# A change to a kernel

A Trainium2 kernel in raw Bass. Each change is traced through the code before it is run; then its result is given, and at the end why.

## The inputs

The reference program's inputs, by name, type and shape:

~~~text
x: float32 [8, 64, 256]
ctx_1024: float32 [8, 1601, 256]
L0_xattn_Wq: float32 [256, 256]
L0_xattn_bq: float32 [256]
L0_xattn_Wk: float32 [256, 256]
L0_xattn_bk: float32 [256]
L0_xattn_Wv: float32 [256, 256]
L0_xattn_bv: float32 [256]
L0_xattn_Wo: float32 [256, 256]
L0_xattn_bo: float32 [256]
L0_attn_Wq: float32 [256, 256]
L0_attn_bq: float32 [256]
L0_attn_Wl: float32 [256, 64]
L0_attn_bl: float32 [64]
L0_attn_Wk: float32 [64, 256]
L0_attn_bk: float32 [256]
L0_attn_Wv: float32 [64, 256]
L0_attn_bv: float32 [256]
L0_attn_Wo: float32 [256, 256]
L0_attn_bo: float32 [256]
L0_ffn_gate_w: bfloat16 [32, 256]
L0_ffn_bias: float32 [32]
L0_ffn_W1: bfloat16 [32, 256, 128]
L0_ffn_W3: bfloat16 [32, 256, 128]
L0_ffn_W2: bfloat16 [32, 128, 256]
L0_ffn_sw1: bfloat16 [128, 256]
L0_ffn_sw3: bfloat16 [128, 256]
L0_ffn_sw2: bfloat16 [256, 128]
L1_xattn_Wq: float32 [256, 256]
L1_xattn_Wkv: float32 [256, 32]
L1_xattn_Wo: float32 [256, 256]
L1_attn_Wqkv: float32 [768, 256]
L1_attn_bqkv: float32 [768]
L1_attn_Wout: float32 [256, 256]
L1_attn_bout: float32 [256]
L1_attn_gamma: float32 [256]
L1_attn_beta: float32 [256]
L1_ffn_Wg: float32 [256, 8]
L1_ffn_bg: float32 [8]
L1_ffn_W1: float32 [8, 256, 1024]
L1_ffn_b1: float32 [8, 1024]
L1_ffn_W2: float32 [8, 1024, 256]
L1_ffn_b2: float32 [8, 256]
~~~

## The kernel

This version passes the check below. Parts that the changes do not touch are left out, as marked.

~~~python
import concourse.bass as bass
from concourse import mybir
from contextlib import ExitStack
F32 = mybir.dt.float32
BF16 = mybir.dt.bfloat16
F16 = mybir.dt.float16
U32 = mybir.dt.uint32
I32 = mybir.dt.int32
ALU = mybir.AluOpType
ACT = mybir.ActivationFunctionType
AX = mybir.AxisListType
P = 128
NB, T, D = 8, 64, 256
TOK = NB * T
TT = TOK // P
C = D // P
H, HD = 16, 16
SCALE = HD ** -0.5
NEG = -3.0e38
EPS = 1e-5
S = 1601
KT_N = -(-S // P)
SP = KT_N * P
K_LAST = S - (KT_N - 1) * P
NPART = 6
KQ = NPART * HD
KQ2 = KQ + 2
NH, HS = 2 * NB, 7
REM0 = 3 * 512
REM = S - REM0
REM_AT = REM + REM % 2
CH = 13
E0, E0T, I0, K0, CAP = 32, 33, 128, 4, 256
E1, DH = 8, 1024
XS = 64.0
MORE = TOK // P - 1
NBLK = E1 + MORE
HC = DH // P
WSLOTS = 4
W_COLS = {"0x": 0, "0a": 4 * D, "1x": 6 * D + 64, "1a": 8 * D + 96, "g": 12 * D + 96}
W_TOTAL = 12 * D + 96 + E1
BC = {n: 2 * i for i, n in enumerate(["0x_q", "0x_k", "0x_v", "0a_q", "0a_k", "0a_v", "1a_q", "1a_k", "1a_v"])}
BC_L = 18
BR = {n: D * i for i, n in enumerate(["0x_o", "0a_o", "1a_o", "gamma", "beta"])}
BR_E, BR_G, BR_TOTAL = 5 * D, 5 * D + E0, 5 * D + E0 + E1
CF = {"ident": 0, "vmask": 128, "iota": 132, "blk": 260, "power": 276}
CF_TOTAL = 280
CB = {"ident": 0, "mask": 128, "upper": 640, "ones": 768}
CB_TOTAL = 896
def build(nc, a, out, scratch_x, scratch_y, scratch_g):
    with ExitStack() as ctx:
        def sb(name, shape, dt=F32):
            return ctx.enter_context(nc.sbuf_tensor(name, shape, dt))
        def sem(name):
            return ctx.enter_context(nc.semaphore(name))
        cf = sb("const_f32", [P, CF_TOTAL])
        cb = sb("const_bf16", [P, CB_TOTAL], BF16)
        wall = sb("attn_weights", [P, C, W_TOTAL])
        wkv_sb = sb("context_kv_weights", [P, C, 32])
        wkv_l = sb("latent_kv_weights", [64, 2 * D])
        bcol = sb("bias_columns", [P, 20])
        brow = sb("bias_rows", [P, BR_TOTAL])
        gate_w = sb("gate_weights", [P, C, E0], BF16)
        x = sb("x", [P, TT, D])
        xn = sb("xn", [P, TT, D])
        xb = sb("x_plus_bias", [P, TT, D])
        xnT = sb("xnT", [P, C, TOK])
        srcT = sb("ctx64T", [P, C, TOK])
        yT = sb("yT", [P, C, TOK])
        stats = sb("ln_stats", [P, TT, 6])
        mv = sb("ln_mean_var", [P, TT, 2])
        rstd = sb("ln_rstd", [P, TT, 1])
        zero_f = sb("zeros", [P, D])
        gelu_warm = sb("gelu_warm", [P, 1])
        kT = sb("ctx_kT", [P, NB, SP], BF16)
        v_ctx = sb("ctx_v", [P, NB, KT_N, 32])
        R1 = sb("region1", [P, 11008])
        ctx_ring = [R1[:, i * C * SP:(i + 1) * C * SP].rearrange("p (c s) -> p c s", c=C) for i in range(3)]
        HALF = C * DH
        halves = [R1[:, i * HALF:(i + 1) * HALF] for i in range(5)] + [
            kT[:].rearrange("p b s -> p (b s)").bitcast(F32)[:, i * HALF:(i + 1) * HALF] for i in range(3)]
        w1_s = [halves[2 * i].rearrange("p (c n) -> p c n", c=C) for i in range(WSLOTS)]
        w2_s = [halves[2 * i + 1].rearrange("p (k n) -> p k n", k=HC) for i in range(WSLOTS)]
        v_flat = v_ctx[:].rearrange("p b t n -> p (b t n)")
        b2_s = v_flat[:, 0:NBLK * D].rearrange("p (j n) -> p j n", j=NBLK)
        b1_s = v_flat[:, NBLK * D:NBLK * D + NBLK * HC].rearrange("p (j k) -> p j k", j=NBLK)
        R2 = sb("region2", [P, 15200])
        used = [0]
        def r2(n, dt=F32):
            at = used[0]
            used[0] += n
            assert used[0] <= 15200
            ap = R2[:, at:at + n]
            return ap if dt == F32 else ap.bitcast(dt)
        used[0] = C * TOK + C * 4 * TOK + NB * 8 * 34
        kvT_sb = [r2(512) for _ in range(2)]
# ... lines 97 to 112 left out
        qf = r2(TT * D).rearrange("p (a n) -> p a n", n=HD)
        q_r1 = r2(TT * D).rearrange("p (a n) -> p a n", n=HD)
        Qs = r2(TT * H * KQ // 2, BF16).rearrange("p (a n) -> p a n", n=KQ)
        QT = r2(TT * H * P // 2, BF16).rearrange("p (b h q) -> p b h q", b=NB, h=H)
        NP_ = 4
        probs = [r2(1024) for _ in range(NP_)]
        mp = [r2(16).rearrange("p (q c) -> p q c", c=4) for _ in range(2)]
        nm = r2(4)
        NM = [r2(4, BF16).rearrange("p (q c) -> p q c", c=2) for _ in range(2)]
# ... lines 122 to 166 left out
        ps = ctx.enter_context(nc.psum_tensor("ps", [P, 8, 512], F32))
        def bank(i, n=512):
            return ps[:, i, 0:n]
# ... lines 170 to 172 left out
        ident_b = cb[:, 0:128]
        mask_b = cb[:, CB["mask"]:CB["mask"] + 512]
        upper_b = cb[:, CB["upper"]:CB["upper"] + 128]
        ones_b = cb[:, CB["ones"]:CB["ones"] + 128]
        def w(key, at, n):
            o = W_COLS[key] + at
            return lambda c, lo=0, k=n: wall[:, c, o + lo:o + lo + k]
        def chunks_by(u):
            return min(CH * NH, CH + 3 * (u + 1), 20 + -(-CH * (u + 1) // HS))
        QUERY_TURNS = {(g, 5): (1 + g // 2, g % 2) for g in range(2 * TT - 2)}
        def key_tiles(s):
            return [k for k in (2 * s, 2 * s + 1) if k < KT_N]
        def sems(prefix, names):
            return {n: sem(f"{prefix}_{n}") for n in names.split()}
        const_in = sem("const_in")
        wall_in = sem("wall_in")
        wall_late_in = sem("wall_late_in")
        wkv_in = sem("wkv_in")
        misc_in = sem("misc_in")
        ctx_in = [sem(f"ctx_in{i}") for i in range(3)]
        prep = sem("prep")
        var_ready = sem("var_ready")
        rstd_ready = sem("rstd_ready")
        dve_chain = [sem("dve_chain"), 0]
        pool_chain = [sem("pool_chain"), 0]
        kv = sems("kv", "proj turn_sb turned raw split dup keys_ps keys_lo keys_hi vals")
        ATT = "ln xt_ps xt bk q_ps k_ps v_ps lat_ps lat qe ke ve v0 xb sc z ex pt_ps pt pv y yt_ps yt o_ps x"
        PER_STAGE = {"ln": TT, "xt_ps": 2, "xt": 2, "bk": 1, "q_ps": 2, "k_ps": 2, "v_ps": NB, "lat_ps": 0, "lat": 0,
                     "qe": 2, "ke": 8, "ve": 4, "v0": 1, "xb": 1, "sc": TT, "z": TT, "ex": TT, "pt_ps": TT, "pt": 2 * TT,
                     "pv": TT, "y": TT, "yt_ps": 2, "yt": 2, "o_ps": TT, "x": TT}
        att = sems("attn", ATT)
        st = {n: {**att, "stage": i} for i, n in enumerate(("0x", "0a", "1a"))}
        st["0x"]["front"] = 6
        def base(s, name):
            return s["stage"] * PER_STAGE[name] if "stage" in s else 0
        mq = sems("mq", "ln xt_ps xt q_ps qf qs qdup qt_ps qt a_ps a_max nm row_ps row s_ps exp pv o o_ps y y_ps yt out_ps x")
        m0 = sems("m0", "ln xt_ps xt x_hi x_lo log_ps sig mask pos_ps gate gt_ps gt up_a up_b silu t g r hi mid lo down x gates_out")
        gb_in = [sem(f"gb_in{i}") for i in range(4)]
        w0_in = [sem(f"w0_in{i}") for i in range(4)]
        m1 = sems("m1", "zero zeroed ln xt_ps xt log_ps mask pos_ps slot sent h_ps act y_ps y back out xg_ps xgt")
        w1_in = [sem(f"w1_in{i}") for i in range(WSLOTS)]
        w2_in = [sem(f"w2_in{i}") for i in range(WSLOTS)]
        bias_in = sem("bias_in")
        more_bias_in = sem("more_bias_in")
        stored = sem("stored")
        XG = [(0, 1), (1, 5), (5, NBLK)]
        xg_in = [sem(f"xg_in{i}") for i in range(len(XG))]
        out_done = sem("out_done")
        def link(eng, chain, ins):
            chain[1] += 1
            ins.then_inc(chain[0], 1)
            eng.wait_ge(chain[0], chain[1])
        def bc(ap, shape):
            return ap.to_broadcast(shape)
        CFG = {"0x": (True, "0x_q", "0x_k", "0x_v", "0x_o", srcT),
               "0a": (False, "0a_q", "0a_k", "0a_v", "0a_o", xnT),
               "1a": (True, "1a_q", "1a_k", "1a_v", "1a_o", xnT)}
        block = ctx.enter_context(nc.Block())
        @block.sync
        def _(sp):
# ... lines 233 to 245 left out
            sp.wait_ge(kv["proj"], NB)
            sp.wait_ge(m0["ln"], TT)
            for n in range(4):
                sp.dma_start(w0[n], a["moe0"][n]).then_inc(w0_in[n], 16)
# ... lines 250 to 259 left out
            def expert(j):
                return j if j < E1 else sp.value_load(f_bi[0:1, j - E1:j - E1 + 1], min_val=0, max_val=E1 - 1)
            def load_w1(j):
                sp.dma_start(w1_s[j % WSLOTS], w1_v[bass.ds(expert(j), 1)].rearrange("e p c n -> p (e c) n")).then_inc(w1_in[j % WSLOTS], 16)
            def load_w2(j):
                sp.dma_start(w2_s[j % WSLOTS], w2_v[bass.ds(expert(j), 1)].rearrange("e p k n -> p (e k) n")).then_inc(w2_in[j % WSLOTS], 16)
            def store(lo_, hi_):
                sp.wait_ge(m1["y"], hi_)
                sp.dma_start(scratch_y[lo_ * P:hi_ * P, :].rearrange("(j p) n -> p j n", p=P), y_f[:, lo_:hi_, :]).then_inc(stored, 16)
# ... lines 269 to 273 left out
            load_w1(2)
            sp.wait_ge(mq["pv"], NH * HS)
            sp.dma_start(b1_s[:, 0:E1, :], a["b1"]).then_inc(bias_in, 16)
            sp.dma_start(b2_s[:, 0:E1, :].rearrange("p j n -> p (j n)"), a["b2row"].partition_broadcast(P)).then_inc(bias_in, 16)
# ... lines 278 to 285 left out
            for j in range(WSLOTS, NBLK):
                sp.wait_ge(m1["h_ps"], 2 * (j - WSLOTS + 1))
                load_w1(j)
                sp.wait_ge(m1["y_ps"], j - WSLOTS + 1)
                load_w2(j)
                if j == 7:
# ... lines 292 to 299 left out
        def _(pool):
            def lk(ins):
                link(pool, pool_chain, ins)
            for i in range(3):
                pool.memset(ctx_ring[i][:, :, S:SP], 0.0).then_inc(prep, 1)
            for i in range(2):
                pool.memset(Ks[i][:, :, KQ:KQ2], 1.0).then_inc(prep, 1)
            lk(pool.memset(v_ctx[:], 0.0))
            lk(pool.memset(v_ctx[:, :, :, 16:17], 1.0))
# ... lines 309 to 313 left out
            def context_tile(b):
                pool.wait_ge(kv["raw"], b + 1)
                pool.tensor_copy(v_ctx[:, b, :, 0:16], kvs[b % 2][:, :, 16:32]).then_inc(kv["vals"], 1)
                k6 = Ks[b % 2][:, :, 0:KQ].rearrange("p t (g d) -> p t g d", d=HD)
                pool.wait_ge(kv["split"], b + 1)
                pool.tensor_copy(k6[:, :, 2], k6[:, :, 0])
                pool.tensor_copy(k6[:, :, 4], k6[:, :, 0])
                pool.tensor_copy(k6[:, :, 5], k6[:, :, 1]).then_inc(kv["dup"], 3)
            roots = [0]
            def root(lo_=0, hi_=TT):
                roots[0] += 1
                pool.wait_ge(var_ready, roots[0])
                lk(pool.tensor_scalar(rstd[:, lo_:hi_], mv[:, lo_:hi_, 1:2], EPS, None, ALU.add))
                pool.tensor_tensor(rstd[:, lo_:hi_], rstd[:, lo_:hi_], cf[:, CF["power"]:CF["power"] + hi_ - lo_].unsqueeze(2), ALU.pow).then_inc(rstd_ready, 1)
            def attn(n, clear):
# ... lines 329 to 336 left out
                root()
                pool.wait_ge(s["ln"], base(s, "ln") + TT)
                pool.tensor_tensor(xb[:], src_x[:], bc(brow[:, o:o + D].unsqueeze(1), [P, TT, D]),
                                   ALU.add).then_inc(s["xb"], 1)
                if n == "1a":
                    root()
            context_tile(0)
            pool.wait_ge(misc_in, 16 * 6)
            pool.wait_ge(const_in, 32)
            attn("0x", False)
            for b in range(1, NB):
                context_tile(b)
            attn("0a", False)
            root()
            pool.wait_ge(m0["ln"], TT)
            for n in range(E0T):
                pool.wait_ge(m0["hi"], n + 1)
                if n >= 2:
                    pool.wait_ge(m0["lo"], n - 1)
                pool.tensor_tensor(hr[n % 2], t2[n % 2], hp[n % 4][0], ALU.subtract).then_inc(m0["r"], 1)
            root(0, 1)
            root(1, TT)
            for t in range(TT):
                a_ = slice(t * H, (t + 1) * H)
                Qg = Qs[:, a_, :].rearrange("p a (g d) -> p a g d", d=HD)
                pool.wait_ge(mq["qf"], t + 1)
                if t:
                    lk(pool.tensor_tensor(q_r1[:, a_, :], qf[:, a_, :], Qg[:, :, 0], ALU.subtract))
                    pool.tensor_copy(Qg[:, :, 1], Qg[:, :, 0])
                    lk(pool.tensor_copy(Qg[:, :, 2], q_r1[:, a_, :]))
                    pool.tensor_tensor(Qg[:, :, 4], q_r1[:, a_, :], Qg[:, :, 2], ALU.subtract)
                    pool.tensor_copy(Qg[:, :, 3], Qg[:, :, 0])
                else:
                    pool.tensor_copy(Qg[:, :, 1], Qg[:, :, 0])
                    pool.tensor_copy(Qg[:, :, 3], Qg[:, :, 0])
                    pool.wait_ge(mq["qs"], 1)
                pool.tensor_copy(Qg[:, :, 5], Qg[:, :, 2]).then_inc(mq["qdup"], 1)
            pool.wait_ge(mq["x"], TT)
            attn("1a", True)
            root()
            pool.wait_ge(m1["ln"], TT)
            pool.wait_ge(m1["zeroed"], 16)
            pool.wait_ge(m1["slot"], 2)
            for t in range(TT):
                pool.indirect_dma_start(
                    out=scratch_x[:, :], out_offset=bass.IndirectOffsetOnAxis(ap=f_si[:, t:t + 1], axis=0),
                    in_=xn[:, t, :], in_offset=None).then_inc(m1["sent"], 16)
            pool.wait_ge(stored, 16 * 4)
            for t in range(TT):
                pool.indirect_dma_start(
                    out=y_back[:, t, :], out_offset=None,
                    in_=scratch_y[:, :], in_offset=bass.IndirectOffsetOnAxis(ap=f_si[:, t:t + 1], axis=0)
                ).then_inc(m1["back"], 16)
        @block.scalar
        def _(act):
# ... lines 392 to 399 left out
            def kv_projected(b):
                act.wait_ge(kv["proj"], b + 1)
                if b >= 2:
                    act.wait_ge(kv["turned"], b - 1)
                act.activation(kvT_sb[b % 2][0:96, :], ps[0:96, b % 2, :], ACT.Copy)
                act.activation(kvT_sb[b % 2][96:128, 0:P], ps[96:128, b % 2, 0:P], ACT.Copy).then_inc(kv["turn_sb"], 2)
            def kv_turned(b):
                act.wait_ge(kv["turned"], b + 1)
                if b >= 2:
                    act.wait_ge(kv["vals"], b - 1)
                    act.wait_ge(kv["split"], b - 1)
                src = ps[:, 2 + b % 2, :].rearrange("p (u g n) -> p g u n", u=4, g=4)
                act.activation(kvs[b % 2][:, 0:12, :].rearrange("p (g u) n -> p g u n", g=3), src[:, 0:3], ACT.Copy)
                act.activation(kvs[b % 2][:, 12, :], src[:, 3, 0], ACT.Copy).then_inc(kv["raw"], 1)
            def keys_turned(b):
                act.wait_ge(kv["keys_ps"], b + 1)
                act.activation(kT[0:KQ2, b, 0:1024], ps[0:KQ2, 4, :].bitcast(BF16), ACT.Copy).then_inc(kv["keys_lo"], 1)
            def turned_x(s):
                act.wait_ge(s["xt_ps"], base(s, "xt_ps") + 1)
                act.activation(xnT[:, 0, :], bank(s.get("front", 0)), ACT.Copy).then_inc(s["xt"], 1)
            def attn_front(n):
                masked, qb, kb, vb, ob, src = CFG[n]
# ... lines 422 to 428 left out
                for m in range(C):
                    act.wait_ge(s["q_ps"], base(s, "q_ps") + m + 1)
                    act.activation(q_T[:, m, :], bank((f or 2) + m), ACT.Identity,
                                   bias=bcol[:, BC[qb] + m:BC[qb] + m + 1]).then_inc(s["qe"], 1)
# ... lines 433 to 440 left out
                if n != "0a":
                    act.wait_ge(s["v0"], 2 if s["stage"] == 0 else 4)
                for xh in range(2):
                    act.activation(v_sm[64 * xh:64 * xh + 64, 0:4, :, 16 * xh:16 * xh + 16],
                                   ps[64 * xh:64 * xh + 64, 6, :].rearrange("p (b j d) -> p b j d", b=4, j=8),
                                   ACT.Copy).then_inc(s["ve"], 1)
                yield
            def attn_back(n):
                masked, qb, kb, vb, ob, src = CFG[n]
                s = st[n]
                for i in range(TT + 1):
                    if i < TT:
                        act.wait_ge(s["z"], base(s, "z") + i + 1)
                        act.activation(z[i % 2], z[i % 2], ACT.Exp, scale=SCALE).then_inc(s["ex"], 1)
                    if i >= 1:
                        t = i - 1
                        act.wait_ge(s["pt_ps"], base(s, "pt_ps") + t + 1)
                        if t >= 2:
                            act.wait_ge(s["pv"], base(s, "pv") + t - 1)
                        act.activation(pT[t % 2][:, 0:4, :], bank(4).rearrange("p (j q) -> p j q", j=4), ACT.Copy).then_inc(s["pt"], 1)
                for c in range(C):
                    act.wait_ge(s["yt_ps"], base(s, "yt_ps") + c + 1)
                    act.activation(yT[:, c, :], bank(c), ACT.Identity,
                                   bias=bcol[:, BC[vb] + c:BC[vb] + c + 1]).then_inc(s["yt"], 1)
            def attn(n):
                for _ in attn_front(n):
                    pass
                attn_back(n)
# ... lines 469 to 482 left out
            turned_x(m0)
            act.wait_ge(m0["xt"], 2)
            act.activation(xp[0], xnT[:], ACT.Copy, scale=XS).then_inc(m0["x_hi"], 1)
            act.wait_ge(m0["log_ps"], 1)
            act.activation(g_sc, bank(4, TT * E0).rearrange("p (t e) -> p t e", e=E0), ACT.Exp, scale=-1.0 / XS).then_inc(m0["sig"], 1)
            def mid(n):
                act.wait_ge(m0["r"], n + 1)
                act.activation(hp[n % 4][1], hr[n % 2], ACT.Copy).then_inc(m0["mid"], 1)
            for n in range(E0T):
                act.wait_ge(m0["up_a"], n + 1)
                if n >= 2:
                    act.wait_ge(m0["t"], n - 1)
                act.activation(sa[n % 2], bank(n % 2), ACT.Silu, scale=1.0 / XS).then_inc(m0["silu"], 1)
                if n == 0:
                    act.wait_ge(m0["gt_ps"], 1)
                    act.activation(gT[0:E0, :], ps[0:E0, 5, :], ACT.Copy).then_inc(m0["gt"], 1)
                if n >= 1:
                    mid(n - 1)
                act.wait_ge(m0["g"], n + 1)
                if n >= 4:
                    act.wait_ge(m0["down"], n - 3)
                act.activation(hp[n % 4][0], t2[n % 2], ACT.Copy).then_inc(m0["hi"], 1)
            mid(E0T - 1)
            act.wait_ge(mq["xt_ps"], 1)
            act.activation(xnT[:, :, 0:P], ps[:, 6, 0:256].rearrange("p (c q) -> p c q", c=C), ACT.Copy).then_inc(mq["xt"], 1)
            def scaled_queries(t):
                act.wait_ge(mq["q_ps"], t + 1)
                q_ps = bank((7, 6, 7, 0)[t], D).rearrange("p (h d) -> p h d", h=H)
                act.mul(qf[:, t * H:(t + 1) * H, :], q_ps, SCALE)
                act.mul(Qs[:, t * H:(t + 1) * H, 0:HD], q_ps, SCALE).then_inc(mq["qf"], 1)
            def queries_turned(t, h8, at):
                act.wait_ge(mq["qt_ps"], 2 * t + h8 + 1)
                act.activation(QT[0:KQ, 2 * t:2 * t + 2, 8 * h8:8 * h8 + 8, :].rearrange("p b h q -> p h b q"),
                               ps[0:KQ, at, :].bitcast(BF16).rearrange("p (h b q) -> p h b q", h=8, b=2), ACT.Copy).then_inc(mq["qt"], 1)
            scaled_queries(0)
            for c in range(C):
                act.wait_ge(mq["xt_ps"], 2 + c)
                act.activation(xnT[:, c, P:TOK], bank(c, TOK - P), ACT.Copy).then_inc(mq["xt"], 1)
            queries_turned(0, 0, 2)
            queries_turned(0, 1, 3)
            for t in range(1, TT):
                scaled_queries(t)
            def row(g):
                act.wait_ge(mq["row_ps"], g + 1)
                act.activation(QT[KQ:KQ2, g // 2, 8 * (g % 2):8 * (g % 2) + 8, :],
                               ps[KQ:KQ2, 6, :].rearrange("p (h q) -> p h q", h=8), ACT.Copy).then_inc(mq["row"], 1)
            def sums_out(g):
                act.wait_ge(mq["pv"], HS * (g + 1))
                if g >= 2:
                    act.wait_ge(mq["o_ps"], g - 1)
                act.activation(oT[g % 2], bank(7, P), ACT.Copy).then_inc(mq["o"], 1)
            def y_out(b):
                act.wait_ge(mq["y_ps"], b + 1)
                act.activation(yT[:, :, b * T:(b + 1) * T], ps[:, 6, 256:384].rearrange("p (x q) -> p x q", x=2), ACT.Copy).then_inc(mq["yt"], 1)
            row(0)
            for g in range(NH):
                for s_ in range(HS):
                    u = g * HS + s_
                    n_keys = len(key_tiles(s_))
                    act.wait_ge(mq["s_ps"], u + 1)
                    if u >= NP_:
                        act.wait_ge(mq["pv"], u - NP_ + 1)
                    pr = 2 * (u % 2)
                    act.activation(probs[u % NP_][:, 0:512 * n_keys],
                                   ps[:, pr:pr + n_keys, :].rearrange("p b n -> p (b n)"), ACT.Exp).then_inc(mq["exp"], 1)
                    if s_ == 0 and g >= 1:
                        sums_out(g - 1)
# ... lines 550 to 565 left out
            for j in range(NBLK):
                if j == E1:
                    act.wait_ge(more_bias_in, 32 * MORE)
                if j >= 2:
                    act.wait_ge(m1["y_ps"], j - 1)
                for hh in range(2):
                    act.wait_ge(m1["h_ps"], 2 * j + hh + 1)
# ... lines 573 to 577 left out
        def _(dve):
            def lk(ins):
                link(dve, dve_chain, ins)
            dve.wait_ge(prep, 5)
            def split_keys(b):
                kf = kvs[b % 2][:, :, 0:16]
                k6 = Ks[b % 2][:, :, 0:KQ].rearrange("p t (g d) -> p t g d", d=HD)
                dve.wait_ge(kv["raw"], b + 1)
                if b >= 2:
                    dve.wait_ge(kv["keys_ps"], b - 1)
                lk(dve.tensor_copy(k6[:, :, 0], kf))
                lk(dve.tensor_tensor(k_r1, kf, k6[:, :, 0], ALU.subtract))
                lk(dve.tensor_copy(k6[:, :, 1], k_r1))
                dve.tensor_tensor(k6[:, :, 3], k_r1, k6[:, :, 1], ALU.subtract).then_inc(kv["split"], 1)
            def keys_turned(b):
                dve.wait_ge(kv["keys_ps"], b + 1)
                dve.tensor_copy(kT[0:KQ2, b, 1024:SP], ps[0:KQ2, 5, :].bitcast(BF16)[:, 0:SP - 1024]).then_inc(kv["keys_hi"], 1)
            variances = [0]
            def measure(src, lo_=0, hi_=TT):
                for t in range(lo_, hi_):
                    ins = dve.bn_stats(stats[:, t, :], src[:, t, :])
                lk(ins)
                for t in range(lo_, hi_):
                    ins = dve.bn_aggr(mv[:, t, :], stats[:, t, :])
                variances[0] += 1
                ins.then_inc(var_ready, 1)
                return variances[0]
            def scale(src, dst, done, n, lo_=0, hi_=TT):
                dve.wait_ge(rstd_ready, n)
                for t in range(lo_, hi_):
                    ins = dve.tensor_scalar(dst[:, t, :], src[:, t, :], mv[:, t, 0:1], rstd[:, t, :], ALU.subtract, ALU.mult)
                    if done is not None:
                        ins.then_inc(done, 1)
                if done is None:
                    lk(ins)
            def normalise(src, dst, done):
                scale(src, dst, done, measure(src))
            def turned_x(s):
                dve.wait_ge(s["xt_ps"], base(s, "xt_ps") + 2)
                dve.tensor_copy(xnT[:, 1, :], bank(s.get("front", 0) + 1)).then_inc(s["xt"], 1)
            def attn_front(n):
                masked, qb, kb, vb, ob, src = CFG[n]
# ... lines 620 to 628 left out
                for v in range(4):
                    dve.tensor_scalar(k_Tm[:, 0, v, :], bank(f or 4), bcol[:, BC[kb]:BC[kb] + 1], vmask[:, v:v + 1],
                                      ALU.add, ALU.mult).then_inc(s["ke"], 1)
                yield
                dve.wait_ge(s["v_ps"], base(s, "v_ps") + 8)
                if n != "0a":
                    dve.wait_ge(s["v0"], 2 if s["stage"] == 0 else 4)
                for xh in range(2):
                    dve.tensor_copy(v_sm[64 * xh:64 * xh + 64, 4:8, :, 16 * xh:16 * xh + 16],
                                    ps[64 * xh:64 * xh + 64, 7, :].rearrange("p (b j d) -> p b j d", b=4, j=8)).then_inc(s["ve"], 1)
                yield
            def attn_back(n):
                masked, qb, kb, vb, ob, src = CFG[n]
                s = st[n]
                for i in range(TT + 2):
                    if i < TT:
# ... lines 645 to 650 left out
                        dve.tensor_tensor(z[i % 2].rearrange("p (h k) -> p h k", k=T), sc,
                                          bc(mx[i % 2].unsqueeze(2), [P, 16, T]), ALU.subtract).then_inc(s["z"], 1)
                    if 1 <= i <= TT:
                        t = i - 1
                        dve.wait_ge(s["pt_ps"], base(s, "pt_ps") + t + 1)
                        if t >= 2:
                            dve.wait_ge(s["pv"], base(s, "pv") + t - 1)
                        dve.tensor_copy(pT[t % 2][:, 4:8, :], bank(5).rearrange("p (j q) -> p j q", j=4)).then_inc(s["pt"], 1)
                    if i >= 2:
                        t = i - 2
                        o = bank(6 + t % 2, 272).rearrange("p (j n) -> p j n", n=34)
                        dve.wait_ge(s["pv"], base(s, "pv") + t + 1)
                        lk(dve.reciprocal(rs[t % 2], o[:, :, 32:34]))
                        dve.tensor_tensor(y_sm[:, t, :].rearrange("p (j x d) -> p j x d", j=8, x=2),
                                          o[:, :, 0:32].rearrange("p j (x d) -> p j x d", x=2),
                                          bc(rs[t % 2].unsqueeze(3), [P, 8, 2, HD]), ALU.mult).then_inc(s["y"], 1)
                dve.wait_ge(s["xb"], base(s, "xb") + 1)
                for t in range(TT):
                    dve.wait_ge(s["o_ps"], base(s, "o_ps") + t + 1)
                    at = bank(2 + t, D)
                    if n != "1a":
                        dve.tensor_tensor(x[:, t, :], at, xb[:, t, :], ALU.add).then_inc(s["x"], 1)
                    else:
                        ins = dve.tensor_tensor(un[:, t, :], at, xb[:, t, :], ALU.add)
# ... lines 675 to 681 left out
            def after_stage(s):
                dve.wait_ge(s["x"], base(s, "x") + TT)
            def attn(n):
                for _ in attn_front(n):
                    pass
                attn_back(n)
# ... lines 688 to 707 left out
            dve.wait_ge(m0["x_hi"], 1)
            dve.scalar_tensor_tensor(out=xp[1], in0=xnT[:], scalar=XS, in1=xp[0], op0=ALU.mult, op1=ALU.subtract).then_inc(m0["x_lo"], 1)
            dve.wait_ge(m0["sig"], 1)
            lk(dve.tensor_scalar(g_sc, g_sc, 1.0, None, ALU.add))
# ... lines 712 to 732 left out
            dve.scalar_tensor_tensor(out=g_w, in0=ps[:, 4, 128:256].rearrange("p (t e) -> p t e", e=E0),
                                     scalar=float(CAP), in1=g_w, op0=ALU.is_lt, op1=ALU.mult).then_inc(m0["gate"], 1)
            def lo(n):
                dve.wait_ge(m0["mid"], n + 1)
                dve.tensor_tensor(hp[n % 4][2], hr[n % 2], hp[n % 4][1], ALU.subtract).then_inc(m0["lo"], 1)
            for n in range(E0T):
                dve.wait_ge(m0["silu"], n + 1)
# ... lines 740 to 747 left out
                if n == 0:
                    dve.nop().then_inc(m0["g"], 1)
                else:
                    if n >= 2:
                        dve.wait_ge(m0["r"], n - 1)
                    dve.wait_ge(gb_in[n % 4], 16 * (n // 4 + (n % 4 != 0)))
                    dve.tensor_tensor(t2[n % 2], gb[n % 4], tb, ALU.mult).then_inc(m0["g"], 1)
                if n >= 1:
                    lo(n - 1)
            lo(E0T - 1)
            dve.wait_ge(m0["down"], E0T)
            y0 = ps[:, 6:8, :].rearrange("p b (t n) -> p (b t) n", n=D)
            dve.tensor_tensor(x[:, 0, :], y0[:, 0, :], x[:, 0, :], ALU.add).then_inc(m0["x"], 1)
            dve.wait_ge(m0["x"], 1)
            first = measure(x, 0, 1)
            dve.tensor_tensor(x[:, 1:TT, :], y0[:, 1:TT, :], x[:, 1:TT, :], ALU.add).then_inc(m0["x"], TT - 1)
            after_stage(m0)
            rest = measure(x, 1, TT)
            scale(x, xn, mq["ln"], first, 0, 1)
            scale(x, xn, mq["ln"], rest, 1, TT)
            Qg = Qs[:, 0:H, :].rearrange("p a (g d) -> p a g d", d=HD)
            dve.wait_ge(mq["qf"], 1)
            lk(dve.tensor_tensor(q_r1[:, 0:H, :], qf[:, 0:H, :], Qg[:, :, 0], ALU.subtract))
            dve.tensor_copy(Qg[:, :, 2], q_r1[:, 0:H, :]).then_inc(mq["qs"], 1)
            dve.wait_ge(mq["qs"], 1)
            dve.tensor_tensor(Qg[:, :, 4], q_r1[:, 0:H, :], Qg[:, :, 2], ALU.subtract).then_inc(mq["qs"], 1)
            def maxima(lo_, hi_):
                for n in range(lo_, hi_):
                    g, j = n // CH, n % CH
                    dve.wait_ge(mq["a_ps"], n + 1)
                    if j < CH - 1:
                        ins = dve.tensor_reduce(mp[g % 2][:, j // 3, j % 3:j % 3 + 1], bank(4 + n % 2), AX.X, ALU.max)
                    else:
                        ins = dve.tensor_reduce(mp[g % 2][:, :, 3], bank(4 + n % 2, 4 * REM_AT).rearrange("p (q k) -> p q k", q=4)[:, :, 0:REM],
                                                AX.X, ALU.max)
                    ins.then_inc(mq["a_max"], 1)
                    if j == CH - 1:
                        dve.wait_ge(mq["a_max"], CH * (g + 1))
                        lk(dve.tensor_reduce(nm, mp[g % 2], AX.X, ALU.max, negate=True))
                        if g >= 2:
                            dve.wait_ge(mq["row_ps"], g - 1)
                        lk(dve.tensor_copy(NM[g % 2][:, :, 0], nm))
                        dve.tensor_tensor(NM[g % 2][:, :, 1], nm, NM[g % 2][:, :, 0], ALU.subtract).then_inc(mq["nm"], 1)
            def outputs(g):
                dve.wait_ge(mq["o_ps"], g + 1)
                o = ps[:, 6, 0:P].rearrange("p (c n) -> p c n", c=4)
                lk(dve.reciprocal(rc[g % 2], o[:, :, 16]))
                b, r = g // 2, g % 2
                if b >= 2:
                    dve.wait_ge(mq["y_ps"], b - 1)
                dve.tensor_tensor(yn[b % 2][:, r], o[:, :, 0:16], bc(rc[g % 2].unsqueeze(2), [P, 4, HD]), ALU.mult).then_inc(mq["y"], 1)
            def add_out(t):
                dve.wait_ge(mq["out_ps"], t + 1)
                dve.tensor_tensor(x[:, t, :], bank(4 + t % 2, D), x[:, t, :], ALU.add).then_inc(mq["x"], 1)
            maxima(0, chunks_by(-1))
# ... lines 803 to 848 left out
            def block_turned(j):
                dve.wait_ge(m1["xg_ps"], j + 1)
                if j >= 2:
                    dve.wait_ge(m1["h_ps"], 2 * (j - 1))
                dve.tensor_copy(xgT[j % 2], bank(0, D).rearrange("p (c n) -> p c n", c=C)).then_inc(m1["xgt"], 1)
# ... lines 854 to 856 left out
            for j in range(NBLK):
                if j + 2 < NBLK:
                    block_turned(j + 2)
                if j == E1:
                    dve.wait_ge(more_bias_in, 32 * MORE)
                dve.wait_ge(m1["y_ps"], j + 1)
                dve.tensor_tensor(y_f[:, j, :], bank(3 + j % 2, D), b2_s[:, j, :], ALU.add).then_inc(m1["y"], 1)
            dve.wait_ge(m1["back"], 16 * TT)
            dve.tensor_tensor(x[:], x[:], y_back, ALU.add).then_inc(m1["out"], 1)
        @block.tensor
        def _(pe):
# ... lines 868 to 870 left out
            def kv_project(b):
                pe.wait_ge(ctx_in[b % 3], 16 * (b // 3 + 1))
                if b >= 2:
                    pe.wait_ge(kv["turn_sb"], 2 * (b - 1))
                for c in range(C):
                    for g in range(4):
                        n = 512 if g < 3 else P
                        ins = pe.matmul(ps[32 * g:32 * g + 32, b % 2, 0:n], wkv_sb[:, c, :], ctx_ring[b % 3][:, c, 512 * g:512 * g + n],
                                        start=(c == 0), stop=(c == C - 1))
                ins.then_inc(kv["proj"], 1)
            def kv_turn(b):
                pe.wait_ge(kv["turn_sb"], 2 * (b + 1))
                if b >= 2:
                    pe.wait_ge(kv["raw"], b - 1)
                for u in range(4):
                    r = P if u == 0 else 96
                    ins = pe.transpose(ps[:, 2 + b % 2, u * P:u * P + r], kvT_sb[b % 2][0:r, u * P:(u + 1) * P], ident[0:r, 0:r])
                ins.then_inc(kv["turned"], 1)
            def keys_turn(b):
                pe.wait_ge(kv["dup"], 3 * (b + 1))
                pe.wait_ge(kv["split"], b + 1)
                if b >= 1:
                    pe.wait_ge(kv["keys_lo"], b)
                    pe.wait_ge(kv["keys_hi"], b)
                for t in range(KT_N):
                    at = ps[0:KQ2, 4 + t // 8, :].bitcast(BF16)[:, (t % 8) * P:(t % 8 + 1) * P]
                    ins = pe.transpose(at, Ks[b % 2][:, t, 0:KQ2], ident_b)
                ins.then_inc(kv["keys_ps"], 1)
            def turn_x(s):
                pe.wait_ge(s["ln"], base(s, "ln") + TT)
                for c in range(C):
                    for t in range(TT):
                        ins = pe.transpose(ps[:, s.get("front", 0) + c, t * P:(t + 1) * P], xn[:, t, c * P:(c + 1) * P], ident)
                    ins.then_inc(s["xt_ps"], 1)
            def mm2(dst, lhs, rhs):
                for c in range(C):
                    ins = pe.matmul(dst, lhs(c), rhs(c), start=(c == 0), stop=(c == C - 1))
                return ins
            def attn_front(n):
# ... lines 910 to 917 left out
                yield
                pe.wait_ge(s["xt"], base(s, "xt") + 2)
                if n == "0a":
                    mm2(ps[0:64, 6, :], lambda c: wl(c), lambda c: xnT[:, c, :]).then_inc(s["lat_ps"], 1)
                for m in range(C):
                    mm2(bank((f or 2) + m), lambda c: wq(c, m * P, P), lambda c: xnT[:, c, :]).then_inc(s["q_ps"], 1)
# ... lines 924 to 951 left out
            def attn_back(n):
# ... lines 953 to 971 left out
                def turn_probs(t):
                    pe.wait_ge(s["ex"], base(s, "ex") + t + 1)
                    if t >= 1:
                        pe.wait_ge(s["pt"], base(s, "pt") + 2 * t)
                    zv = z[t % 2].rearrange("p (r m v k) -> p r m (v k)", r=2, m=2, v=4)
                    for j in range(8):
                        m, r, vp = j // 4, (j // 2) % 2, j % 2
                        ins = pe.transpose(ps[:, 4 + j // 4, (j % 4) * P:(j % 4 + 1) * P],
                                           zv[:, r, m, vp * P:(vp + 1) * P], ident)
                    ins.then_inc(s["pt_ps"], 1)
                def values(t):
                    pe.wait_ge(s["pt"], base(s, "pt") + 2 * t + 2)
                    if t >= 2:
                        pe.wait_ge(s["y"], base(s, "y") + t - 1)
                    for j in range(8):
                        for b2 in range(2):
                            ins = pe.matmul(ps[64 * b2:64 * b2 + 64, 6 + t % 2, j * 34:(j + 1) * 34],
                                            pT[t % 2][:, j, 64 * b2:64 * b2 + 64], v_sm[:, 2 * t + b2, j, :],
                                            start=True, stop=True, skip_group_check=True)
                    ins.then_inc(s["pv"], 1)
                for i in range(TT + 2):
                    if i < TT:
# ... lines 994 to 1001 left out
                for c in range(C):
                    for t in range(TT):
                        ins = pe.transpose(ps[:, c, t * P:(t + 1) * P], y_sm[:, t, c * P:(c + 1) * P], ident)
                    ins.then_inc(s["yt_ps"], 1)
                pe.wait_ge(s["yt"], base(s, "yt") + 2)
                for t in range(TT):
                    mm2(bank(2 + t, D), lambda c: yT[:, c, t * P:(t + 1) * P],
                        lambda c: wo(c)).then_inc(s["o_ps"], 1)
            def attn(n):
                for _ in attn_front(n):
                    pass
                attn_back(n)
# ... lines 1014 to 1042 left out
            def up(n):
                wn = w0[n % 4]
                pe.wait_ge(w0_in[n % 4], 16 * (n // 4 + 1))
                if n >= 2:
                    pe.wait_ge(m0["t"], n - 1)
                for half, dst in ((0, n % 2), (1, 2 + n % 2)):
                    for c in range(C):
                        for k in range(2):
                            ins = pe.matmul(bank(dst), wn[:, c * 256 + half * 128:c * 256 + half * 128 + 128], xp[k][:, c, :],
                                            start=(c == 0 and k == 0), stop=(c == 1 and k == 1))
                    ins.then_inc(m0["up_a" if half == 0 else "up_b"], 1)
            up(0)
            up(1)
# ... lines 1056 to 1065 left out
            def down(n):
                pe.wait_ge(m0["lo"], n + 1)
                for t in range(TT):
                    for k in range(3):
                        ins = pe.matmul(ps[:, 6 + t // 2, (t % 2) * D:(t % 2) * D + D], hp[n % 4][k][:, t * P:(t + 1) * P],
                                        w0[n % 4][:, 512:768], start=(n == 0 and k == 0 and t % 2 == 0),
                                        stop=(n == E0T - 1 and k == 2), skip_group_check=True)
                ins.then_inc(m0["down"], 1)
            for n in range(E0T):
                if n >= 2:
                    up(n)
                if n >= 2:
                    down(n - 2)
            down(E0T - 2)
            down(E0T - 1)
            wq, wo = w("1x", 0, D), w("1x", D + 32, D)
            pe.wait_ge(mq["ln"], 1)
            pe.wait_ge(m0["x"], TT)
            for c in range(C):
                ins = pe.transpose(ps[:, 6, c * P:(c + 1) * P], xn[:, 0, c * P:(c + 1) * P], ident)
            ins.then_inc(mq["xt_ps"], 1)
            def queries(t):
                pe.wait_ge(mq["xt"], 3 if t else 1)
                if t == 2:
                    pe.wait_ge(mq["qf"], 1)
                mm2(bank((7, 6, 7, 0)[t], D), lambda c: xnT[:, c, t * P:(t + 1) * P], lambda c: wq(c)).then_inc(mq["q_ps"], 1)
            def turn_queries(t, h8, at):
                if t == 0:
                    pe.wait_ge(mq["qs"], 2)
                else:
                    pe.wait_ge(mq["qt"], 2 * t + h8)
                pe.wait_ge(mq["qdup"], t + 1)
                for i in range(8):
                    ins = pe.transpose(ps[0:KQ, at, :].bitcast(BF16)[:, i * P:(i + 1) * P], Qs[:, t * H + 8 * h8 + i, :], ident_b)
                ins.then_inc(mq["qt_ps"], 1)
            def maxima(lo_, hi_):
                for n in range(lo_, hi_):
                    g, j = n // CH, n % CH
                    b, r = g // 2, g % 2
                    if j == 0:
                        pe.wait_ge(mq["qt"], 2 * (b // 2) + r + 1)
                    if n >= 2:
                        pe.wait_ge(mq["a_max"], n - 1)
                    at = 4 + n % 2
                    if j < CH - 1:
                        h, c = 8 * r + 2 * (j // 3), j % 3
                        ins = pe.matmul(bank(at), QT[0:KQ, b, h:h + 2, :].rearrange("p h q -> p (h q)"),
                                        kT[0:KQ, b, 512 * c:512 * c + 512], start=True, stop=True)
                    else:
                        for q in range(4):
                            h = 8 * r + 2 * q
                            ins = pe.matmul(ps[:, at, q * REM_AT:q * REM_AT + REM], QT[0:KQ, b, h:h + 2, :].rearrange("p h q -> p (h q)"),
                                            kT[0:KQ, b, REM0:S], start=True, stop=True, skip_group_check=True)
                    ins.then_inc(mq["a_ps"], 1)
            def rows(g):
                pe.wait_ge(mq["nm"], g + 1)
                if g >= 1:
                    pe.wait_ge(mq["row"], g)
                if g >= 2:
                    pe.wait_ge(mq["y"], g - 1)
                if g >= 3:
                    pe.wait_ge(mq["yt"], (g - 1) // 2)
                for q in range(4):
                    ins = pe.matmul(ps[KQ:KQ2, 6, q * P:(q + 1) * P], NM[g % 2][:, q, :], ident_b, start=True, stop=True, skip_group_check=True)
                ins.then_inc(mq["row_ps"], 1)
            def scores(u):
                g, s_ = u // HS, u % HS
                b, r = g // 2, g % 2
                if s_ == 0:
                    pe.wait_ge(mq["row"], g + 1)
                if u >= 2:
                    pe.wait_ge(mq["exp"], u - 1)
                for i, k in enumerate(key_tiles(s_)):
                    ins = pe.matmul(bank(2 * (u % 2) + i), kT[0:KQ2, b, k * P:(k + 1) * P],
                                    QT[0:KQ2, b, 8 * r:8 * r + 8, :].rearrange("p h q -> p (h q)"), start=True, stop=True)
                ins.then_inc(mq["s_ps"], 1)
            def values(u):
                g, s_ = u // HS, u % HS
                b = g // 2
                pe.wait_ge(mq["exp"], u + 1)
                if s_ == 0 and g >= 1:
                    pe.wait_ge(mq["o"], g)
                for i, k in enumerate(key_tiles(s_)):
                    rows_ = P if k < KT_N - 1 else K_LAST
                    for c in range(4):
                        ins = pe.matmul(ps[32 * c:32 * c + 32, 7, 0:P], v_ctx[0:rows_, b, k, :],
                                        probs[u % NP_][0:rows_, 512 * i + P * c:512 * i + P * (c + 1)], start=(k == 0), stop=(k == KT_N - 1),
                                        skip_group_check=True)
                ins.then_inc(mq["pv"], 1)
            def turn_out(g):
                pe.wait_ge(mq["o"], g + 1)
                pe.wait_ge(mq["row"], min(g + 2, NH))
                pe.wait_ge(mq["qt"], min(2 * TT, 2 + sum(at <= (g + 1, 1) for at in QUERY_TURNS)))
                pe.transpose(ps[:, 6, 0:P], oT[g % 2], ident).then_inc(mq["o_ps"], 1)
            def turn_y(b):
                pe.wait_ge(mq["y"], 2 * b + 2)
                pe.transpose(ps[:, 6, 256:384], yn[b % 2].rearrange("p r c d -> p (r c d)"), ident).then_inc(mq["y_ps"], 1)
            def project_out(t):
                pe.wait_ge(mq["yt"], 2 * t + 2)
                if t >= 2:
                    pe.wait_ge(mq["x"], t - 1)
                mm2(bank(4 + t % 2, D), lambda c: yT[:, c, t * P:(t + 1) * P], lambda c: wo(c)).then_inc(mq["out_ps"], 1)
            queries(0)
            pe.wait_ge(mq["ln"], TT)
            for c in range(C):
                for t in range(1, TT):
                    ins = pe.transpose(ps[:, c, (t - 1) * P:t * P], xn[:, t, c * P:(c + 1) * P], ident)
                ins.then_inc(mq["xt_ps"], 1)
            turn_queries(0, 0, 2)
            turn_queries(0, 1, 3)
# ... lines 1176 to 1179 left out
            maxima(2 * TT, chunks_by(-1))
            pe.wait_ge(mq["qf"], TT)
            rows(0)
            scores(0)
# ... lines 1184 to 1208 left out
            turn_x(m1)
            pe.wait_ge(m1["xt"], 2)
            for t in range(TT):
                ins = mm2(ps[:, 2, t * 8:(t + 1) * 8], lambda c: xnT[:, c, t * P:(t + 1) * P], lambda c: wg(c))
# ... lines 1213 to 1222 left out
            def turn_block(j):
                for i, (lo_, _) in enumerate(XG):
                    if j == lo_:
                        pe.wait_ge(xg_in[i], 16)
                if j >= 1:
                    pe.wait_ge(m1["xgt"], j)
                for c in range(C):
                    ins = pe.transpose(ps[:, 0, c * P:(c + 1) * P], xg[:, j, c * P:(c + 1) * P], ident)
                ins.then_inc(m1["xg_ps"], 1)
            def up(j):
                pe.wait_ge(m1["xgt"], j + 1)
                pe.wait_ge(w1_in[j % WSLOTS], 16 * (j // WSLOTS + 1))
                for hh in range(2):
                    if j >= 2:
                        pe.wait_ge(m1["act"], 2 * (j - 2) + hh + 1)
                    for k in range(4 * hh, 4 * hh + 4):
                        ins = mm2(ps[:, (1, 6)[j % 2] + hh, (k % 4) * P:(k % 4 + 1) * P],
                                  lambda c: w1_s[j % WSLOTS][:, c, k * P:(k + 1) * P], lambda c: xgT[j % 2][:, c, :])
                    ins.then_inc(m1["h_ps"], 1)
            def down(j):
                pe.wait_ge(w2_in[j % WSLOTS], 16 * (j // WSLOTS + 1))
                if j >= 2:
                    pe.wait_ge(m1["y"], j - 1)
                for k in range(HC):
                    if k % 4 == 0:
                        pe.wait_ge(m1["act"], 2 * j + k // 4 + 1)
                    ins = pe.matmul(bank(3 + j % 2, D), hT[j % 2][:, k, :], w2_s[j % WSLOTS][:, k, :],
                                    start=(k == 0), stop=(k == HC - 1))
                ins.then_inc(m1["y_ps"], 1)
            turn_block(0)
            up(0)
# ... lines 1254 to 1260 left out
def kernel(**inputs):
# ... lines 1262 to 1266 left out
    def cols(b):
        return b.reshape(C, P).T
# ... lines 1269 to 1309 left out
    cb[:, CB["mask"]:CB["mask"] + 512] = _np.tile(_np.where(k[None] > q[:, None], NEG, 0.0), (1, 8))
# ... lines 1311 to 1314 left out
    aps = {k: nc.dram_tensor("in_" + k, v.shape, mybir.dt.from_np(v.dtype), kind="ExternalInput").ap() for k, v in ar.items()}
    out = nc.dram_tensor("out_0", (TOK, D), F32, kind="ExternalOutput").ap()
    sx = nc.dram_tensor("slots_x", (NBLK * P, D), F32, kind="Internal").ap()
    sy = nc.dram_tensor("slots_y", (NBLK * P, D), F32, kind="Internal").ap()
    sg = nc.dram_tensor("gates", (E0, TOK), F32, kind="Internal").ap()
# ... lines 1320 to 1323 left out
~~~

## The check

Each version is built for the chip and then run in the instruction-level simulator with its race detector on. The run must end, and the outputs must be finite and agree with the reference within bounds. A version can fail by a data race, a semaphore race, a deadlock, NaN or inf, wrong values, a read of memory that it has not written, or a refusal by the build. The simulator fills memory that was never written with NaN and refuses most reads of bytes that still belong to an earlier tile.

## Change 1, to the kernel above

~~~diff
--- before.py
+++ after.py
@@ -72,6 +72,7 @@
         rstd = sb("ln_rstd", [P, TT, 1])
         zero_f = sb("zeros", [P, D])
         gelu_warm = sb("gelu_warm", [P, 1])
+        exp_warm = sb("exp_warm", [P, 1])
         kT = sb("ctx_kT", [P, NB, SP], BF16)
         v_ctx = sb("ctx_v", [P, NB, KT_N, 32])
         R1 = sb("region1", [P, 11008])
@@ -205,7 +206,7 @@
         st["0x"]["front"] = 6
         def base(s, name):
             return s["stage"] * PER_STAGE[name] if "stage" in s else 0
-        mq = sems("mq", "ln xt_ps xt q_ps qf qs qdup qt_ps qt a_ps a_max nm row_ps row s_ps exp pv o o_ps y y_ps yt out_ps x")
+        mq = sems("mq", "ln xt_ps xt q_ps qhi qf qs qdup qt_ps qt qt_b a_ps a_max nm row_ps row s_ps exp pv o o_ps y y_ps yt out_ps x")
         m0 = sems("m0", "ln xt_ps xt x_hi x_lo log_ps sig mask pos_ps gate gt_ps gt up_a up_b silu t g r hi mid lo down x gates_out")
         gb_in = [sem(f"gb_in{i}") for i in range(4)]
         w0_in = [sem(f"w0_in{i}") for i in range(4)]
@@ -359,7 +360,7 @@
             for t in range(TT):
                 a_ = slice(t * H, (t + 1) * H)
                 Qg = Qs[:, a_, :].rearrange("p a (g d) -> p a g d", d=HD)
-                pool.wait_ge(mq["qf"], t + 1)
+                pool.wait_ge(mq["qf" if t else "qhi"], t + 1)
                 if t:
                     lk(pool.tensor_tensor(q_r1[:, a_, :], qf[:, a_, :], Qg[:, :, 0], ALU.subtract))
                     pool.tensor_copy(Qg[:, :, 1], Qg[:, :, 0])
@@ -367,7 +368,6 @@
                     pool.tensor_tensor(Qg[:, :, 4], q_r1[:, a_, :], Qg[:, :, 2], ALU.subtract)
                     pool.tensor_copy(Qg[:, :, 3], Qg[:, :, 0])
                 else:
-                    pool.tensor_copy(Qg[:, :, 1], Qg[:, :, 0])
                     pool.tensor_copy(Qg[:, :, 3], Qg[:, :, 0])
                     pool.wait_ge(mq["qs"], 1)
                 pool.tensor_copy(Qg[:, :, 5], Qg[:, :, 2]).then_inc(mq["qdup"], 1)
@@ -508,6 +508,11 @@
             def scaled_queries(t):
                 act.wait_ge(mq["q_ps"], t + 1)
                 q_ps = bank((7, 6, 7, 0)[t], D).rearrange("p (h d) -> p h d", h=H)
+                if t == 0:
+                    act.mul(Qs[:, 0:H, 0:HD], q_ps, SCALE).then_inc(mq["qhi"], 1)
+                    act.wait_ge(mq["qhi"], 1)
+                    act.activation(Qs[:, 0:H, HD:2 * HD], Qs[:, 0:H, 0:HD], ACT.Copy).then_inc(mq["qf"], 1)
+                    return
                 act.mul(qf[:, t * H:(t + 1) * H, :], q_ps, SCALE)
                 act.mul(Qs[:, t * H:(t + 1) * H, 0:HD], q_ps, SCALE).then_inc(mq["qf"], 1)
             def queries_turned(t, h8, at):
@@ -518,10 +523,13 @@
             for c in range(C):
                 act.wait_ge(mq["xt_ps"], 2 + c)
                 act.activation(xnT[:, c, P:TOK], bank(c, TOK - P), ACT.Copy).then_inc(mq["xt"], 1)
-            queries_turned(0, 0, 2)
+            act.wait_ge(mq["qt_ps"], 1)
+            act.activation(QT[0:KQ, 0:2, 0:4, :].rearrange("p b h q -> p h b q"),
+                           ps[0:KQ, 2, 0:256].bitcast(BF16).rearrange("p (h b q) -> p h b q", h=4, b=2), ACT.Copy).then_inc(mq["qt"], 1)
             queries_turned(0, 1, 3)
             for t in range(1, TT):
                 scaled_queries(t)
+            act.activation(exp_warm[:], xnT[:, 0, 0:1], ACT.Exp)
             def row(g):
                 act.wait_ge(mq["row_ps"], g + 1)
                 act.activation(QT[KQ:KQ2, g // 2, 8 * (g % 2):8 * (g % 2) + 8, :],
@@ -766,11 +774,15 @@
             scale(x, xn, mq["ln"], first, 0, 1)
             scale(x, xn, mq["ln"], rest, 1, TT)
             Qg = Qs[:, 0:H, :].rearrange("p a (g d) -> p a g d", d=HD)
-            dve.wait_ge(mq["qf"], 1)
-            lk(dve.tensor_tensor(q_r1[:, 0:H, :], qf[:, 0:H, :], Qg[:, :, 0], ALU.subtract))
-            dve.tensor_copy(Qg[:, :, 2], q_r1[:, 0:H, :]).then_inc(mq["qs"], 1)
+            q_ps = bank(7, D).rearrange("p (h d) -> p h d", h=H)
+            dve.wait_ge(mq["qhi"], 1)
+            dve.scalar_tensor_tensor(Qg[:, :, 2], q_ps, SCALE, Qg[:, :, 0], ALU.mult, ALU.subtract).then_inc(mq["qs"], 1)
+            lk(dve.scalar_tensor_tensor(q_r1[:, 0:H, :], q_ps, SCALE, Qg[:, :, 0], ALU.mult, ALU.subtract))
             dve.wait_ge(mq["qs"], 1)
             dve.tensor_tensor(Qg[:, :, 4], q_r1[:, 0:H, :], Qg[:, :, 2], ALU.subtract).then_inc(mq["qs"], 1)
+            dve.wait_ge(mq["qt_ps"], 1)
+            dve.tensor_copy(QT[0:KQ, 0:2, 4:8, :].rearrange("p b h q -> p h b q"),
+                            ps[0:KQ, 6, 0:256].bitcast(BF16).rearrange("p (h b q) -> p h b q", h=4, b=2)).then_inc(mq["qt_b"], 1)
             def maxima(lo_, hi_):
                 for n in range(lo_, hi_):
                     g, j = n // CH, n % CH
@@ -1086,17 +1098,19 @@
             ins.then_inc(mq["xt_ps"], 1)
             def queries(t):
                 pe.wait_ge(mq["xt"], 3 if t else 1)
-                if t == 2:
-                    pe.wait_ge(mq["qf"], 1)
+                if t == 1:
+                    pe.wait_ge(mq["qt_b"], 1)
                 mm2(bank((7, 6, 7, 0)[t], D), lambda c: xnT[:, c, t * P:(t + 1) * P], lambda c: wq(c)).then_inc(mq["q_ps"], 1)
             def turn_queries(t, h8, at):
                 if t == 0:
                     pe.wait_ge(mq["qs"], 2)
+                    pe.wait_ge(mq["qf"], 1)
                 else:
                     pe.wait_ge(mq["qt"], 2 * t + h8)
                 pe.wait_ge(mq["qdup"], t + 1)
                 for i in range(8):
-                    ins = pe.transpose(ps[0:KQ, at, :].bitcast(BF16)[:, i * P:(i + 1) * P], Qs[:, t * H + 8 * h8 + i, :], ident_b)
+                    to, j = (6, i - 4) if (t, h8) == (0, 0) and i >= 4 else (at, i)
+                    ins = pe.transpose(ps[0:KQ, to, :].bitcast(BF16)[:, j * P:(j + 1) * P], Qs[:, t * H + 8 * h8 + i, :], ident_b)
                 ins.then_inc(mq["qt_ps"], 1)
             def maxima(lo_, hi_):
                 for n in range(lo_, hi_):
@@ -1104,6 +1118,8 @@
                     b, r = g // 2, g % 2
                     if j == 0:
                         pe.wait_ge(mq["qt"], 2 * (b // 2) + r + 1)
+                    if n == 6:
+                        pe.wait_ge(mq["qt_b"], 1)
                     if n >= 2:
                         pe.wait_ge(mq["a_max"], n - 1)
                     at = 4 + n % 2
~~~

### Trace

1. Hunks in order:
   - `exp_warm`: a new [P,1] SBUF tensor.
   - Semaphores `qhi` and `qt_b` join `mq`.
   - Pool, t=0: waits `qhi` rather than `qf`, and no longer copies group 0 of `Qs` to group 1.
   - ACT `scaled_queries(0)`: writes group 0 (`qhi`), then copies group 0 to group 1 (`qf`). `qf[:, 0:H]` is not written.
   - ACT: turns only heads 0–3 from bank 2, and a dummy Exp goes to `exp_warm`.
   - DVE: group 2 and `q_r1` come straight from bank 7, and a new copy takes heads 4–7 from bank 6 to `QT` (`qt_b`).
   - PE `queries`: `qf` wait at t=2 replaced by a `qt_b` wait at t=1.
   - PE `turn_queries(0, ...)`: adds a `qf` wait; heads 4–7 of the first half go to bank 6.
   - PE `maxima`: waits `qt_b` at n=6.

2. Space and semaphore supply. The printed tensors sum as follows in bytes per partition: 1120+1792+25408+256+2048+80+5280+128 = 36112; x, xn, xb 12288; xnT, srcT, yT 12288; statistics 144; zeros 1024; gelu_warm 4; kT 26624; v_ctx 13312; R1 44032; R2 60800. The total is 206628 against about 212992. Lines 122 to 166 are left out and could hold more, so no exact total can be formed, but growth is 4 bytes, or a small padded slot. The printed semaphores number about 150 of 256 on the core, of which some are reserved, and two more fit.

3. Does anything still read `qf[:, 0:H]`? The old reader was the DVE subtraction `qf[:, 0:H, :]`, which is removed. Pool reads `qf[:, a_, :]` only under `if t:`, and ACT still writes those slices. No unwritten read arises.

4. Counts of `qf`. ACT gives 1 from the t=0 group-1 copy, then 2, 3, 4. Pool at t=1 waits 2, at t=3 waits 4; PE waits `TT` = 4. All are reachable and keep their meaning. `qhi` has one increment and every wait is for 1; `qt_b` likewise. ACT's own wait on `qhi` orders its read of group 0 after its write.

5. Are all six groups of `Qs[:, 0:H]` written before the transposes? Group 0 and 1: ACT, with `qf` 1. Group 2: DVE, `qs` 1. Group 4: DVE, `qs` 2, after `wait_ge(mq["qs"], 1)` and the `lk` on `q_r1`. Groups 3 and 5: Pool, `qdup` 1. Pool's group 3 copy follows `qhi`; its group 5 copy follows `qs` 1. Group 3 carries no increment, but it precedes group 5, and each Q7 core serves its own partitions in order, so completion of group 5 on all cores covers it. `turn_queries(0, ...)` waits `qs` 2, `qf` 1 and `qdup` 1: complete.

6. Values and legality of the new DVE instructions. `scalar_tensor_tensor(Qg[:, :, 2], q_ps, SCALE, Qg[:, :, 0], mult, subtract)` forms q·0.25 minus the bf16 head, which is the former residual; multiplying by 0.25 is exact. One input is in PSUM and one in SBUF; the Trainium skill's PSUM page allows at most one PSUM tensor input for VectorE. Outputs lie in SBUF. The positional order follows the keyword order used at `xp[1]`: out, in0, scalar, in1, op0, op1.

7. Could ACT and DVE meet in bank 7? The Trainium skill's PSUM page makes even read against read on one bank and quadrant a collision. At t=0 ACT reads bank 7 only in the first `act.mul`, whose completion gives `qhi`. Its second instruction reads SBUF. DVE reads the projected queries in bank 7 only after `wait_ge(mq["qhi"], 1)`. They are disjoint in time.

8. Could PE overwrite bank 7 early, the `qf` wait at t=2 being gone? Both DVE reads precede `qs` 2: the first by `qs` 1, the second by `lk`. `turn_queries(0, 0, 2)` waits `qs` 2 and `qf` 1 and stands in the printed order after `queries(0)` and before lines 1176–1179. So any later write of bank 7 is ordered after both readers.

9. Bank 6. Earlier contents are the MoE sum, then `xn` transposed into columns 0:256. PE waits `m0["x"]` TT before that transpose, and `queries(0)` waits `xt` 1, which ACT gives after reading bank 6. The split transposes come after. Heads i=4..7 give j=0..3, bf16 columns 0:512, which is fp32 0:256. DVE waits `qt_ps` 1, set by i=7, and reads exactly those columns. The next write there by `queries(1)` waits `qt_b` 1. No other engine uses bank 6 between.

10. Bank 2 and layout. i=0..3 fill bf16 columns 0:512 of bank 2; ACT reads `ps[0:KQ, 2, 0:256]` as 4 heads × 2 × 64 = 512. Destination `QT[0:KQ, 0:2, 0:4, :]` matches, and DVE fills 4:8 with the same rearrangement. ACT and DVE then read different banks and write disjoint bytes of `QT`. Bank 3 is used by the second half, unchanged.

11. Are the unit-step bf16 transposes sound? Each writes 128 contiguous elements starting at a multiple of 256 bytes, so every pair is an aligned word.

12. `maxima` readers of `QT`. For g=0, j=0..5 use h=0 to 3 and need only `qt` 1. n=6 uses h=4 and waits `qt_b`; n=12 loops over h=0,2,4,6 afterwards. r=1 starts at n=13. Batch 1, g=2, starts at n=26. `scores(0)` comes after `maxima(2 * TT, ...)`, which starts at n=8, so PE has passed n=6 provided the omitted calls cover 0 to 7; also, if `queries(1)` lies there, it already waited on `qt_b`. `qt` totals are unchanged.

13. Deadlock? ACT gives `qhi` after `q_ps` 1; DVE gives `qs` 1 and 2; Pool gives `qdup` 1 after `qs` 1; ACT gives `qf` 1. PE then gives `qt_ps` 1; DVE gives `qt_b`. DVE's wait on `qt_ps` comes after it has issued every `mq["ln"]` increment, and after `qs` 2, so PE's waits do not depend on it. ACT's wait on `xt_ps` 2 and 3 is fed by PE before `turn_queries`. No cycle.

14. Aliased memory in R2: does the DVE write to `QT` or the ACT write to group 1 meet earlier tenants? ACT's write follows `q_ps`, behind PE's wait on `m0["x"]` TT, hence behind all MoE `down` work with its DVE and Pool inputs. DVE's write follows `qt_ps`, behind the same plus `qdup` and `qf`.

15. The dummy Exp reads `xnT[:, 0, 0:1]`, written by ACT under `xt` 1; ACT later waited `q_ps` 1, which PE gave after `xt` 1. The input is a normalised finite value, and `exp_warm` has no reader. The next printed writers of `xnT[:, 0, :]` are later ACT instructions.

16. Weighing: no fault was found. The riskiest new access is DVE's read of bank 6 against `queries(1)`, closed by `pe.wait_ge(mq["qt_b"], 1)`; next is DVE's read of bank 7, closed by `qhi` and `qs` 2. The remaining doubt is the omitted call order in lines 1176–1179. The forecast is a pass.

Verdict before the run: it passes the check (chance of passing: 90 in 100).

### Result

The version passed the check. It also gave the right result on a Trainium2 chip.

## Why change 1 passed

A near version failed with a data race:

~~~text
PsumBankConflict: PSUM bank conflict (core 0): DVE READ(ps) and the earlier Activation READ(ps) both use PSUM bank 7, partitions 0-31, and nothing orders them: the earlier instruction is Activation instruction #192 and engine DVE is only synchronized with Activation instructions through #191.
Prior Instruction I-1065 : ACT Activation out=[dt.bfloat16@region2_set+4112:[[30400, 128], [96, 16], [1, 16]]] in=[dt.float32@ps_set+3584:[[4096, 128], [1, 256]], 0, 0.25, 0] func=ActivationFunctionType.Identity  update:S[mq_qf]++1
[cut]
~~~

From that version to this one:

~~~diff
--- before.py
+++ after.py
@@ -511,5 +511,6 @@
                 if t == 0:
                     act.mul(Qs[:, 0:H, 0:HD], q_ps, SCALE).then_inc(mq["qhi"], 1)
-                    act.mul(Qs[:, 0:H, HD:2 * HD], q_ps, SCALE).then_inc(mq["qf"], 1)
+                    act.wait_ge(mq["qhi"], 1)
+                    act.activation(Qs[:, 0:H, HD:2 * HD], Qs[:, 0:H, 0:HD], ACT.Copy).then_inc(mq["qf"], 1)
                     return
                 act.mul(qf[:, t * H:(t + 1) * H, :], q_ps, SCALE)
@@ -782,5 +783,5 @@
             dve.wait_ge(mq["qt_ps"], 1)
             dve.tensor_copy(QT[0:KQ, 0:2, 4:8, :].rearrange("p b h q -> p h b q"),
-                            ps[0:KQ, 2, 256:512].bitcast(BF16).rearrange("p (h b q) -> p h b q", h=4, b=2)).then_inc(mq["qt_b"], 1)
+                            ps[0:KQ, 6, 0:256].bitcast(BF16).rearrange("p (h b q) -> p h b q", h=4, b=2)).then_inc(mq["qt_b"], 1)
             def maxima(lo_, hi_):
                 for n in range(lo_, hi_):
@@ -1098,6 +1099,6 @@
             def queries(t):
                 pe.wait_ge(mq["xt"], 3 if t else 1)
-                if t == 2:
-                    pe.wait_ge(mq["qf"], 1)
+                if t == 1:
+                    pe.wait_ge(mq["qt_b"], 1)
                 mm2(bank((7, 6, 7, 0)[t], D), lambda c: xnT[:, c, t * P:(t + 1) * P], lambda c: wq(c)).then_inc(mq["q_ps"], 1)
             def turn_queries(t, h8, at):
@@ -1109,5 +1110,6 @@
                 pe.wait_ge(mq["qdup"], t + 1)
                 for i in range(8):
-                    ins = pe.transpose(ps[0:KQ, at, :].bitcast(BF16)[:, i * P:(i + 1) * P], Qs[:, t * H + 8 * h8 + i, :], ident_b)
+                    to, j = (6, i - 4) if (t, h8) == (0, 0) and i >= 4 else (at, i)
+                    ins = pe.transpose(ps[0:KQ, to, :].bitcast(BF16)[:, j * P:(j + 1) * P], Qs[:, t * H + 8 * h8 + i, :], ident_b)
                 ins.then_inc(mq["qt_ps"], 1)
             def maxima(lo_, hi_):
~~~

The weakest place is bank 7, where `queries(0)` leaves the projected queries that both ACT and DVE need. The deciding rule is in the Trainium skill's PSUM page and in the message: two engines may not use one bank and quadrant at once, and two reads count.

In the near version ACT read bank 7 twice. The first `act.mul` gave `qhi`; the second read the same PSUM source and gave `qf`. DVE waited only on `qhi`, so its `scalar_tensor_tensor` read of bank 7 had nothing ordering it against the second ACT read. The message shows this: the earlier instruction carries `S[mq_qf]++1`, reads `ps_set+3584` (float 3584 is bank 7), scales by 0.25, and DVE is synchronized one ACT instruction short.

In the passing version ACT waits on `qhi` and takes group 1 from `Qs[:, 0:H, 0:HD]` in SBUF. ACT's only bank 7 read at t=0 then ends before `dve.wait_ge(mq["qhi"], 1)` lets DVE in.

The same rule governs the bank 2 split. In the near version DVE took heads 4–7 from bank 2, columns 256:512, while ACT takes columns 0:256, both after `qt_ps` 1. That pair was likely the next conflict; it is not in the message and was not run alone. Bank 6 separates them, and `pe.wait_ge(mq["qt_b"], 1)` keeps `queries(1)` from overwriting it.

The trace in hindsight. The forecast was right. Step 7 decided it: at t=0 ACT reads bank 7 once, and `qhi` closes that read before DVE starts. Steps 9 and 10 close the bank 6 and bank 2 split.

Step 2 is loose in one number: "The printed semaphores number about 150 of 256"; a recount of the printed names, the two new ones included, gives 139. Its byte sum of 206628 recounts correctly. Step 13's "PE's waits do not depend on it" holds for the PE waits that lead up to `qt_ps` 1; some later ones, such as the two `qt_b` waits, do depend on it, without closing a cycle.

Steps 9 and 12 rest partly on where `queries(1)` onward and the first `maxima` calls stand in the left-out lines, and step 14 on left-out layout. The pass, on simulator and chip, settles the doubts over that call order and over space for the tested build.

To carry over. When a PSUM result is handed to a second engine earlier than before, list every instruction of the first engine that still reads that bank, and check that the semaphore waited on covers the last of them; reads against reads count, and disjoint columns do not help.
